# A change to a kernel

A Trainium2 kernel in raw Bass. Each change is traced through the code before it is run; then its result is given, and at the end why.

## The inputs

From the reference program:

~~~python
kernel_name = 'mk_cond_resid_d4_seqx_r4_9c0c0f'
~~~

The reference program's inputs, by name, type and shape:

~~~text
x: float32 [32, 64, 512]
itok_B_1_198: int32 [32]
itok_B_0_3: int32 [32]
itok_B_0_6: int32 [32]
itok_Bx257_0_4111: int32 [32, 257]
itok_B_37_3939: int32 [32]
L0_cond_weights: float32 [200, 64, 64]
L1_cond_W_base: float32 [512, 512]
L1_cond_Wt: float32 [512, 512]
L1_cond_A: float32 [4, 16, 512]
L1_cond_B_w: float32 [4, 512, 16]
L1_cond_Wp: float32 [512, 512]
L1_cond_scaling: float32 [4]
L2_cond_W: float32 [512, 512]
L2_cond_A: float32 [8, 16, 512]
L2_cond_Bm: float32 [8, 512, 16]
L2_cond_scalings: float32 [8]
L3_cond_Wq: float32 [512, 512]
L3_cond_Wk: float32 [256, 512]
L3_cond_Wv: float32 [256, 512]
L3_cond_Wo: float32 [512, 512]
L3_cond_q_norm_scale: float32 [64]
L3_cond_k_norm_scale: float32 [64]
L3_cond_k_blocks: float32 [4112, 4, 16, 64]
L3_cond_v_blocks: float32 [4112, 4, 16, 64]
~~~

## The kernel

This version passes the check below. Parts that the changes do not touch are left out, as marked.

~~~python
from contextlib import ExitStack
import numpy as np
import concourse.bass as bass
from concourse import mybir
F32 = mybir.dt.float32
F32R = mybir.dt.float32r
ARENA = 26880
I32 = mybir.dt.int32
U32 = mybir.dt.uint32
ALU = mybir.AluOpType
ACT = mybir.ActivationFunctionType
AX = mybir.AxisListType
NB, T, D, HD = 32, 64, 512, 64
# ... lines 14 to 31 left out
def _columns(table, widths):
    at = 0
    for name, w in widths:
        table[name] = (at, at + w)
        at += w
    return at
NCF = _columns(CF, [("ident", 128), ("band", 320), ("iotac", 256), ("la", 160), ("lb", 160), ("iota16", 16),
                    ("eps", 1), ("inv", 32), ("t", 1), ("e", 1), ("e64", 1), ("m16", 1), ("val", 1), ("m16b", 1), ("valb", 1)])
NCI = _columns(CI, [("cond", 16), ("kvtok", 16), ("idx1", 32), ("idx2", 32), ("kvall", 32), ("kvw", 1),
                    ("c", 1), ("b257", 1)])
# ... lines 42 to 53 stand in the diff
        if G == 1:
            front += [(("io",), 4), (("spA",), 6), (("spB",), 7), (("bw",), 5)]
        for p in range(4 * G, 4 * G + 4):
            front += [(("kv", p), 4 + p % 4)]
            if p == 5:
                front += [(("kill",), 3)]
        if G < NG - 1:
            front += [(("x1", G + 1, fc), fc) for fc in range(4)]
        front += [(("q", p), p % 4 + (4 if G < NG - 1 else 0)) for p in range(4 * G, 4 * G + 4)]
# ... lines 63 to 74 left out
    table, times = {}, [0] * 8
    for key, bank in front:
        table[key] = (bank, times[bank])
        times[bank] += 1
    for banks, uses in (((0, 1), score + [("f", NPAIR - 1)]), ((4, 5, 6, 7), turned), ((2,), outs), ((3,), wide)):
        for i, key in enumerate(uses):
            bank = banks[i % len(banks)]
            table[key] = (bank, times[bank])
# ... lines 83 to 96 stand in the diff
    ctx = ExitStack()
    with ctx:
        S = {name: ctx.enter_context(nc.semaphore("s_" + name)) for name in SEMS}
        def sb(name, shape, dt=F32):
            return ctx.enter_context(nc.sbuf_tensor(name, shape, dt))
        psum = [ctx.enter_context(nc.psum_tensor(f"ps{i}", [128, 512], F32)) for i in range(8)]
        PS = _banks()
        def at_(*key):
            return psum[PS[key][0]]
        def bank(*key):
            return S[f"b{PS[key][0]}"]
        def out_of(*key):
            return S[f"b{PS[key][0]}"], PS[key][1] + 1
        cf = sb("cf", [128, NCF])
        ci = sb("ci", [128, NCI], I32)
        fs = sb("fs", [128, NFS])
        def c(name, p0=0, p1=128):
            a, b = CF[name]
            return cf[p0:p1, a:b]
# ... lines 116 to 118 left out
        def f(name, p0=0, p1=128):
            a, b = FS[name]
            return fs[p0:p1, a:b]
        ident = c("ident")
# ... lines 123 to 125 left out
        cache = nc.sbuf_base
        KVo = sb("KVo", [128, RO, 4, 512])
        at = sb("at", [128, 4, 64])
        bt = sb("bt", [128, 4, 64])
        mk1 = sb("mk1", [128, 32])
        mk2 = sb("mk2", [128, 32])
        w0i = sb("w0i", [128, 16], I32)
        sq = sb("sq", [128, 2, 512])
        yy = sb("yy", [128, 512])
        t1 = sb("t1", [128, 512])
# ... lines 136 to 138 left out
        nt = sb("nt", [128, 2, 512])
        nq = sb("nq", [128, 2, 512])
# ... lines 141 to 143 left out
        io = sb("io", [128, 2, 32], U32)
# ... lines 145 to 155 left out
        d12 = halves("d12", 0, [128, 4, 512])
        x1 = halves("x1", 4096, [128, 4, 512])
        x3 = halves("x3", 8192, [128, 4, 512])
        wkv = halves("wkv", 12288, [128, 4, 512])
        u1 = halves("u1", 16384, [128, 4, 128])
        u12 = halves("u12", 17408, [128, 4, 128])
        v12 = halves("v12", 18432, [128, 512])
        vu = halves("vu", 19456, [128, 128])
        v2 = halves("v2", 19712, [128, 512])
        zs = place("zs", 20736, [128, 512], F32R)
        z2 = halves("z2", 21248, [128, 512])
        v1T = place("v1T", 22272, [128, 4, 128])
        wq = halves("wq", 22784, [128, 4, 512])
        wor = [place("wora", 0, [128, 2, 512]), place("worb", 6656, [128, 2, 512])]
        wo = halves("wo", 1024, [128, 4, 512])
# ... lines 171 to 185 left out
        wt = x3T[:, :, 1024:1536]
        wp = slot(0)
# ... lines 188 to 190 left out
        d2r = slot(2)
        last = slot(3).rearrange("p a n -> p (a n)")
        w0 = last[:, 0:1024].rearrange("p (a b n) -> p a b n", a=2, b=4)
        u2r = last[:, 1024:1536].rearrange("p (k n) -> p k n", k=4)
        v2r = last[:, 1536:2048]
# ... lines 196 to 198 left out
        tmq = slot(2).rearrange("p a n -> p (a n)")
        E = tmp[0:32, 0:672].rearrange("p (i b) -> p i b", b=32)
        r336 = tmp[0:32, 672:1008]
        w336 = tmp[0:32, 1008:1344]
        CA = tmp[:, 1344:1504]
        CB = tmp[0:32, 1504:1664]
        MA = nc.alloc_sbuf_tensor_at("MA", [128, 672], F32R, offset=cache + 4 * 4096)
        MB = nc.alloc_sbuf_tensor_at("MB", [32, 672], F32R, offset=cache + 4 * 4768)
        idx = x3T[:, 3, 512:1024]
        rows = tmp[0:32, 1664:1920]
        win = tmq[0:32, 1344:1664]
        wine = tmq[0:32, 1664:1984]
        small = sb("small", [128, 160])
        ti = sb("ti", [128, 24], I32)
        blk = sb("blk", [32, 21], I32)
        kvf = small[:, 0:1]
        rf = small[:, 1:2]
        oh = small[0:32, 2:18]
        blkf = small[0:32, 18:39]
        bwA = small[:, 39:40]
        bwB = small[0:32, 40:41]
        tA = small[:, 41:57]
        vA = small[:, 57:73]
        gA = small[:, 73:89]
# ... lines 223 to 231 stand in the diff
        QJ = [("q", p, 8 * (p // 4) + p % 4 + 4) for p in PAIRS]
        LATE = (12, 13, 14, 15)
        def late_part(b):
            a, part_ = divmod(b - 2, 4)
            return (LATE[a], part_) if 0 <= a < 4 else (None, 0)
        def pair_out(b):
            p, u = divmod(b - 3, 2)
            return (p, u) if 0 <= p < NPAIR else (None, 0)
        ALL = slice(None)
        def part(t, *ix):
# ... lines 242 to 249 stand in the diff
            def empty(*key):
                b, n = PS[key]
                if n:
                    pe.wait_ge(S[f"b{b}"], n)
                return psum[b]
            def three(ps, w, x, start, stop):
                mm(ps, w[1], x[0], start=start, stop=False)
                mm(ps, w[0], x[1], start=False, stop=False)
                return mm(ps, w[0], x[0], start=False, stop=stop)
            def layer0(G):
                pe.wait_ge(S["x"], 16 * (G + 1))
                pe.wait_ge(S["w0"], G + 1)
                for fc in range(4):
                    ps = empty("x1", G, fc)
                    for p in range(4):
                        ins = mm(ps[:, p * 128:(p + 1) * 128], xs[:, p, fc * 128:(fc + 1) * 128], w0[:, G % 2, p, :],
# ... lines 266 to 287 stand in the diff
                    for i in range(4):
                        ps = empty("d12", i) if j == 0 else at_("d12", i)
# ... lines 290 to 307 stand in the diff
                    ins = mm(ps[:, 0:128], v1T[:, j, :], u2r[:, j, :], start=(j == 0), stop=(j == 3))
                ins.then_inc(S["vu"])
# ... lines 310 to 316 stand in the diff
                ins.then_inc(S["z1"])
                ps = empty("z2", G)
                if G == 0:
                    pe.wait_ge(*out_of("u12"))
                for k in range(4):
                    three(ps[:, :], part(u12, ALL, k, ALL), part(x1, ALL, k, ALL), k == 0, False)
            def ranks_low(G):
                ps = at_("z2", G)
                if G == 0:
                    pe.wait_ge(S["vuc"], 1)
# ... lines 327 to 341 stand in the diff
                if G == 0 and o == 0:
                    pe.wait_ge(S["v12c"], 1)
                mm(ps[:, :], v12[1][:, C], zs[:, :], start=False, stop=False)
                mm(ps[:, :], v12[0][:, C], zs[:, :], start=False, stop=False)
            def second(G, o):
                C = slice(o * 128, o * 128 + 128)
                if o == 0:
                    if G == 0:
                        pe.wait_ge(S["v2c"], 1)
                    pe.wait_ge(S["z2c"], G + 1)
                three(at_("x3", G, o)[:, :], part(v2, ALL, C), part(z2, ALL, ALL), False, True).then_inc(S["x3"])
            def kv(p):
                G = p // 4
                C = slice((p % 4) * 128, (p % 4) * 128 + 128)
# ... lines 356 to 367 left out
                ins.then_inc(S["kv"])
            def q(p):
                C = slice((p % 4) * 128, (p % 4) * 128 + 128)
# ... lines 371 to 374 left out
            def qt(p):
# ... lines 376 to 381 left out
                ins.then_inc(S["qt"])
            def index_old():
# ... lines 384 to 387 left out
                ins.then_inc(S["io"])
            def index_spread():
# ... lines 390 to 396 left out
                mm(ps[0:32, 8:9], E[:, 20, :], ones[:, 0:1], start=True, stop=True).then_inc(S["bw"])
            def index_kill():
                pe.wait_ge(S["cross"], 1)
                ps = empty("kill")
                mm(ps[:, 0:16], CA[:, 0:128], vA, start=True, stop=False)
                mm(ps[:, 0:16], CB[:, 0:128], vB, start=False, stop=True)
                mm(ps[0:32, 16:32], CA[:, 128:160], vA, start=True, stop=False)
                mm(ps[0:32, 16:32], CB[:, 128:160], vB, start=False, stop=True).then_inc(S["kill"])
# ... lines 405 to 416 stand in the diff
                ps = empty("winT")
                for j in range(2):
                    tr(ps[:, j * 32:(j + 1) * 32], wine[:, j * 128:(j + 1) * 128], i32)
                tr(ps[0:64, 64:96], wine[:, 256:320], i32).then_inc(S["winT"])
            pe.wait_ge(S["plain"], 1)
            for w in (512, 512, 256):
                mm(psum[0][:, 0:w], nt[:, 0, 0:128], nt[:, 0, 0:w], start=True, stop=True)
# ... lines 424 to 445 stand in the diff
                if G == 0:
                    pe.wait_ge(S["wkv"], 1)
                if G == 1:
                    index_old()
                    index_spread()
                for p in range(4 * G, 4 * G + 4):
                    kv(p)
# ... lines 453 to 456 left out
                if G == 0:
                    pe.wait_ge(S["wqc"], 1)
# ... lines 459 to 475 left out
            def scores(j):
                b, gp = j // 2, j % 2
                p, h = b // 2, b % 2
                if j % 4 == 0:
                    pe.wait_ge(*out_of("qt", p))
                pe.wait_ge(*out_of("kt", b, gp))
                ps = (empty("s", 2 * j), empty("s", 2 * j + 1))
                C = slice(gp * 256 + h * 128, gp * 256 + h * 128 + 128)
# ... lines 484 to 494 left out
            def values(j):
# ... lines 496 to 503 left out
                for c_, val in enumerate(vals):
                    for g2 in range(2):
                        g = 2 * gp + g2
                        m = 2 * j + (g2 if c_ < 2 else 1)
                        ins = mm(ps[g2 * 64:g2 * 64 + 64, gp * 128:gp * 128 + 128], val[:, g * 64:g * 64 + 64],
                                 PT[:, m % RT, c_ * 128:(c_ + 1) * 128], start=(c_ == 0), stop=(c_ == 2),
                                 skip_group_check=True)
# ... lines 511 to 557 left out
        def _(act):
            copy = nc.scalar.copy
            def x1c(G):
                for fc in range(4):
                    act.wait_ge(S["x1"], 4 * G + fc + 1)
                    copy(x1[0][:, fc, :], at_("x1", G, fc)[:, :]).then_inc(S["x1h"])
            def square(kind, p, i):
                w = 256 if kind == "k" else 512
                act.wait_ge(S["kv" if kind == "k" else "q"], p + 1)
                if i >= 2:
                    act.wait_ge(S["ssum"], i - 1)
                nc.scalar.square(sq[:, i % 2, 0:w], at_("kv" if kind == "k" else "q", p)[:, 0:w]).then_inc(S["sq"])
            def aside(p):
                act.wait_ge(S["q"], p + 1)
                copy(qraw[p - LATE[0]][:, :], at_("q", p)[:, :]).then_inc(bank("q", p))
            def root(kind, p, i):
                act.wait_ge(S["ssum"], i + 1)
                r = ss[:, i % 4, 0:4 if kind == "k" else 8]
                nc.scalar.activation(r, r, ACT.Sqrt, bias=c("eps")).then_inc(S["root"])
            def new_v(p):
                act.wait_ge(S["turned"], p + 1)
                if p >= 2:
                    act.wait_ge(S[f"n{p % 2}"], 16 * (p // 2))
                copy(nt[:, p % 2, 256:512], at_("kv", p)[:, 256:512]).then_inc(bank("kv", p))
# ... lines 582 to 592 stand in the diff
            act.wait_ge(S["wqr"], 16)
            for k in range(4):
                copy(wq[0][:, k, :], wqr[:, k, :]).then_inc(S["wqh"])
            act.wait_ge(S["ang"], 1)
            nc.scalar.activation(sc[:, 0, :], sq[:, 0, :], ACT.Sin)
            nc.scalar.activation(sc[:, 1, :], yy[:, :], ACT.Sin).then_inc(S["sincos"])
            act.wait_ge(S["sincos"], 1)
            def split_wo(i):
                act.wait_ge(S[f"wor{i}"], 16)
                copy(wo[0][:, 2 * i, :], wor[i][:, 0, :])
                copy(wo[0][:, 2 * i + 1, :], wor[i][:, 1, :]).then_inc(S["woh"])
            for G in range(NG):
                for o in range(4):
                    act.wait_ge(S["x3"], 4 * G + o + 1)
                    copy(x3[0][:, o, :], at_("x3", G, o)[:, :]).then_inc(S["x3h"])
                    copy(x3T[:, o, G * 512:(G + 1) * 512], at_("x3", G, o)[:, :]).then_inc(bank("x3", G, o))
# ... lines 609 to 628 left out
            def qtc(p):
                act.wait_ge(S["qt"], p + 1)
                if p >= RQ:
                    act.wait_ge(S["s"], 8 * (p - RQ) + 8)
                if p == 1:
                    act.wait_ge(S["wo"], 2)
                copy(qT[:, p % RQ, :], at_("qt", p)[:, :]).then_inc(bank("qt", p))
# ... lines 636 to 686 left out
        def _(dve):
            v = nc.vector
            steps = [0]
            def mark(ins):
                steps[0] += 1
                ins.then_inc(S["vstep"])
                return steps[0]
            def step(ins):
                dve.wait_ge(S["vstep"], mark(ins))
# ... lines 696 to 699 left out
            def go(chain, n):
                for _ in range(n):
                    next(chain, None)
            v.memset(nt[:, 0, :], 1.0).then_inc(S["plain"])
            def with_identity(k):
# ... lines 705 to 708 left out
                v.tensor_tensor(o2, o2, ident, ALU.add).then_inc(S["d12i"])
            dve.wait_ge(S["id"], 16)
            with_identity(0)
            dve.wait_ge(S["ci"], 16)
# ... lines 713 to 715 left out
            v.tensor_tensor(w0i[:, :], w0i[:, :], cint("c").to_broadcast([128, 16]), ALU.add).then_inc(S["w0i"])
            v.tensor_tensor(ti[:, 2:3], ti[:, 0:1], cint("b257"), ALU.add).then_inc(S["ti"])
            for k in range(1, 4):
                with_identity(k)
                if k == 1:
                    cleared = mark(v.memset(w0[:, :, :, :], 0.0))
                    v.memset(ones[:, :], 1.0).then_inc(S["ones"])
            dve.wait_ge(S["cf"], 16)
            dve.wait_ge(S["vstep"], cleared)
# ... lines 725 to 729 left out
            def blockdiag(G):
                dve.wait_ge(S[f"stage{G}"], 64)
                if G >= 2:
                    dve.wait_ge(S["x1"], 4 * (G - 2) + 4)
                for h in range(2):
                    a = slice(h * 64, h * 64 + 64)
                    idb = c("ident", h * 64, h * 64 + 64)[:, a]
                    ins = v.tensor_tensor(w0[a, G % 2, :, a], stage(G)[a, :, :],
                                          idb.unsqueeze(1).to_broadcast([64, 4, 64]), ALU.add)
                ins.then_inc(S["w0"])
            def low_half(t, ix, src):
                return v.tensor_tensor(t[1][ix], src, t[0][ix], ALU.subtract)
            def x1l(G):
                for fc in range(4):
                    dve.wait_ge(S["x1h"], 4 * G + fc + 1)
                    low_half(x1, (ALL, fc, ALL), at_("x1", G, fc)[:, :]).then_inc(bank("x1", G, fc))
            def lows(high, t, raw):
                for k in range(4):
                    dve.wait_ge(S[high], k + 1)
                    ins = v.tensor_tensor(t[1][:, k, :], raw[:, k, :], t[0][:, k, :], ALU.subtract)
                return ins
            dve.wait_ge(S["fs"], 16)
            for n, nm in enumerate(("qs", "ks")):
                s2 = f(nm).rearrange("p (a b) -> p a b", a=2)
                v.tensor_scalar(gg[:, 2 * n, :, :], s2, 1.0, 8.0, ALU.add, ALU.mult)
# ... lines 755 to 767 stand in the diff
                    yield from lag(v.tensor_scalar(m_, n_, MAGIC, None, ALU.add))
                    yield from lag(v.tensor_scalar(n_, m_, -MAGIC, None, ALU.add))
                    yield from lag(v.scalar_tensor_tensor(dst, n_, -C1, A, ALU.mult, ALU.add))
                    yield from lag(v.scalar_tensor_tensor(m_, n_, -C2, dst, ALU.mult, ALU.add))
                    yield from lag(v.scalar_tensor_tensor(dst, n_, -C3, m_, ALU.mult, ALU.add))
                    if off:
                        yield from lag(v.tensor_scalar(dst, dst, float(np.pi / 2), None, ALU.add))
                    yield from lag(v.tensor_scalar(dst, dst, 3.1415925, -3.1415925, ALU.min, ALU.max))
# ... lines 776 to 808 stand in the diff
                yield from lag(v.scalar_tensor_tensor(r336.rearrange("p (i o) -> p i o", o=16),
                                                      blkf.unsqueeze(2).to_broadcast([32, 21, 16]), 16.0,
                                                      c("iota16", 0, 32).unsqueeze(1).to_broadcast([32, 21, 16]), ALU.mult, ALU.add))
                v.tensor_tensor(E, blkf.unsqueeze(2).to_broadcast([32, 21, 32]),
                                c("ident", 0, 32)[:, 0:32].unsqueeze(1).to_broadcast([32, 21, 32]), ALU.mult).then_inc(S["E"])
                yield from lag(v.tensor_scalar(rows, r336[:, 0:256], oh[:, 0:1], None, ALU.mult))
                for k in range(1, 16):
                    yield from lag(v.scalar_tensor_tensor(rows, r336[:, k:k + 256], oh[:, k:k + 1], rows, ALU.mult, ALU.add))
# ... lines 817 to 824 left out
            def match():
                dve.wait_ge(S["bw"], 1)
                v.tensor_copy(bwA, at_("bw")[:, 0:1])
                v.tensor_copy(bwB, at_("bw")[0:32, 8:9]).then_inc(bank("bw"))
                dve.wait_ge(*out_of("bw"))
                a, b_ = at_("spA"), at_("spB")
                v.tensor_scalar(MA[:, 0:320], a[:, 0:320], bwA, None, ALU.is_equal)
                v.tensor_scalar(MB[:, 0:320], a[0:32, 0:320], bwB, None, ALU.is_equal).then_inc(bank("spA"))
                v.tensor_scalar(MA[:, 320:672], b_[:, 0:352], bwA, None, ALU.is_equal)
                v.tensor_scalar(MB[:, 320:672], b_[0:32, 0:352], bwB, None, ALU.is_equal).then_inc(S["spread"])
                v.scalar_tensor_tensor(CA, b_[:, 192:352], bwA, c("la"), ALU.is_equal, ALU.mult).then_inc(S["spread"])
                v.scalar_tensor_tensor(CB, b_[0:32, 192:352], bwB, c("lb", 0, 32), ALU.is_equal, ALU.mult).then_inc(bank("spB"))
                dve.wait_ge(*out_of("spB"))
                v.tensor_copy(kvf, rf).then_inc(S["cross"])
            def survive():
                dve.wait_ge(S["kill"], 1)
                ps = at_("kill")
                step(v.tensor_scalar(tA, ps[:, 0:16], 0.0, None, ALU.is_equal))
                v.tensor_scalar(tB, ps[0:32, 16:32], 0.0, None, ALU.is_equal).then_inc(bank("kill"))
# ... lines 844 to 851 stand in the diff
                    w = min(320, 336 - k)
                    yield from lag(v.scalar_tensor_tensor(win[:, 0:w], w336[:, k:k + w], oh[:, k:k + 1], win[:, 0:w], ALU.mult,
                                                          ALU.add))
                yield from lag(v.tensor_scalar(wine, win, 0.0, SKIP, ALU.is_equal, ALU.mult))
                v.scalar_tensor_tensor(wine, win, -1.0, wine, ALU.add, ALU.add).then_inc(S["wine"])
            def indices():
                dve.wait_ge(S["winT"], 1)
                ps = at_("winT")
# ... lines 860 to 862 left out
                v.tensor_copy(inw[64:128, :], pr[:, 1, :]).then_inc(bank("winT"))
            def masked_rank(s, G, mk):
                dve.wait_ge(S[s], G + 1)
                v.tensor_tensor(t1[:, :].rearrange("p (b t) -> p b t", b=8),
                                at_(s, G)[:, :].rearrange("p (b t) -> p b t", b=8),
                                mk[:, 8 * G:8 * G + 8].unsqueeze(2).to_broadcast([128, 8, 64]), ALU.mult).then_inc(bank(s, G))
                dve.wait_ge(*out_of(s, G))
            def z1c(G):
                masked_rank("z1", G, mk1)
                step(v.tensor_copy(zs[:, :], t1[:, :]))
                v.tensor_tensor(zs[64:128, :], t1[64:128, :], zs[64:128, :], ALU.subtract).then_inc(S["z1c"])
            def z2c(G):
                masked_rank("z2", G, mk2)
                step(v.tensor_copy(z2[0][:, :], t1[:, :]))
                v.tensor_tensor(z2[1][:, :], t1[:, :], z2[0][:, :], ALU.subtract).then_inc(S["z2c"])
# ... lines 878 to 886 left out
            def scale(kind, p, i):
# ... lines 888 to 891 left out
                scaled(8, at_("q", p), r).then_inc(bank("q", p))
                dve.wait_ge(*out_of("q", p))
            def late_q(p, i, piece, half):
                C, H = slice(half * 256, half * 256 + 256), slice(half * 4, half * 4 + 4)
# ... lines 896 to 905 left out
                if piece == 1:
                    dve.wait_ge(S["scaled"], 2 * (p - LATE[0]) + 2)
                    dve.wait_ge(S["tr"], i + 1)
                    ins = v.tensor_tensor(o1[:, H, :, :], y[:, H, :, :],
# ... lines 910 to 912 left out
                if piece == 2:
                    ins = v.tensor_tensor(o2[:, :, half, :], y[:, :, 1 - half, :],
# ... lines 915 to 917 left out
                if piece == 3:
                    dve.wait_ge(S["straight"], p + 1)
                    dve.wait_ge(S["crossed"], p + 1)
                    dve.wait_ge(S[f"nq{p % 2}"], 16 * (p // 2))
                    ins = v.tensor_tensor(nq[:, p % 2, C], t1[:, C], t2[:, C], ALU.add)
                    if half:
                        ins.then_inc(S["qr"])
            def rotate_q(kind, p, i):
                dve.wait_ge(S["tr"], i + 1)
                v.tensor_tensor(t1[:, :].rearrange("p (h a d) -> p h a d", a=2, d=32),
                                yy[:, :].rearrange("p (h a d) -> p h a d", a=2, d=32),
                                tr_[:, i % RW, 0, :, :].unsqueeze(1).to_broadcast([128, 8, 2, 32]), ALU.mult).then_inc(S["straight"])
            def add_q(p):
                dve.wait_ge(S["straight"], p + 1)
                dve.wait_ge(S["crossed"], p + 1)
                if p >= 2:
                    dve.wait_ge(S[f"nq{p % 2}"], 16 * (p // 2))
                v.tensor_tensor(nq[:, p % 2, :], t1[:, :], t2[:, :], ALU.add).then_inc(S["qr"])
            def key_job(kind, p, i):
# ... lines 937 to 940 left out
                dve.wait_ge(S["tr"], i + 1)
# ... lines 942 to 951 left out
                step(v.reciprocal(r, r))
                if p >= 2:
                    dve.wait_ge(S[f"n{p % 2}"], 16 * (p // 2))
                v.tensor_tensor(nt[:, p % 2, 0:256].rearrange("p (h d) -> p h d", d=64),
                                yy[:, 0:256].rearrange("p (h d) -> p h d", d=64),
                                r.unsqueeze(2).to_broadcast([128, 4, 64]), ALU.mult).then_inc(S["kr"])
            def lows_wo(i):
# ... lines 959 to 969 stand in the diff
                if G == 0:
                    chain = cache_rows()
                if G == 1:
# ... lines 973 to 980 stand in the diff
                go(chain, 99)
                if G == 1:
                    dve.wait_ge(S["io"], 1)
                    v.tensor_copy(io[:, :, :].rearrange("p a b -> p (a b)"), at_("io")[:, 0:64]).then_inc(bank("io"))
                    match()
                for p in range(4 * G, 4 * G + 4):
                    key_job(*KJ[p])
# ... lines 988 to 1009 left out
            def maskb(b):
                at = 64 * (b % 2)
# ... lines 1012 to 1019 left out
            dve.wait_ge(S["qt"], 1)
            v.tensor_copy(qT[:, 0, :], at_("qt", 0)[:, :]).then_inc(bank("qt", 0))
            reduce(*QJ[LATE[3]])
            dve.wait_ge(S["kt"], 2)
            v.tensor_copy(ks[:, 0, 1, 0:384], at_("kt", 0, 1)[:, 0:384]).then_inc(bank("kt", 0, 1))
# ... lines 1025 to 1090 left out
        def _(pool):
            g = nc.gpsimd
            off = bass.IndirectOffsetOnAxis
            def low_x3(G, o):
                pool.wait_ge(*out_of("x3", G, o))
                g.tensor_tensor(x3[1][:, o, :], x3T[:, o, G * 512:(G + 1) * 512], x3[0][:, o, :], ALU.subtract).then_inc(S["x3l"])
            def crossed(kind, p, i):
# ... lines 1098 to 1100 left out
                pool.wait_ge(S["tr"], i + 1)
                pool.wait_ge(*out_of("q", p))
# ... lines 1103 to 1105 left out
            def turns(kind, p, i):
# ... lines 1107 to 1111 left out
                for a in range(2):
                    ins = g.tensor_tensor(tr_[:, i % RW, a, :, :], sc[:, 1 - a, 32 * p:32 * p + 32].unsqueeze(1).to_broadcast([128, 2, 32]),
                                          gg[:, (0 if kind == "q" else 2) + a, :, :], ALU.mult)
                ins.then_inc(S["tr"])
            def staged(p):
                G = p // 4
                g.indirect_dma_start(stage(G)[:, p % 4, :], None, W0[:, :],
                                     off(ap=w0i[:, p:p + 1].bitcast(U32), axis=0)).then_inc(S[f"stage{G}"], 16)
            pool.wait_ge(S["w0i"], 1)
            for p in range(4):
                staged(p)
# ... lines 1123 to 1129 stand in the diff
                b, i = divmod(n, 4)
                event, count = (("s", 4 * b + 2), ("s", 4 * b + 4), ("kt", 2 * b + 4), ("pt", 4 * b + 4))[i]
                pool.wait_ge(S[event], count)
            def old(p):
                if p >= RO:
                    pool.wait_ge(S["pv"], 4 * (p - RO) + 4)
                for h in range(2):
                    for c_ in range(2):
# ... lines 1138 to 1140 left out
                        g.indirect_dma_start(KVo[:, p % RO, h * 2 + c_, :], None, KV[:, :],
                                             off(ap=io[:, c_, b:b + 1], axis=0)).then_inc(S[f"old{p % RO}{h}{c_}"], 16)
            pool.wait_ge(S["sincos"], 1)
            for G in range(NG):
                if G == 3:
                    pool.wait_ge(S["winT"], 1)
                    pool.wait_ge(S["wqc"], 1)
# ... lines 1148 to 1156 left out
                if G == 1:
                    pool.wait_ge(*out_of("io"))
                    pool.wait_ge(S["wkv"], 1)
                    old(0)
                if G == 2:
                    pool.wait_ge(S["x1"], 16)
                    pool.wait_ge(S["v2c"], 1)
# ... lines 1164 to 1168 left out
            pool.wait_ge(S["kv"], 13)
            g.tensor_copy(mask[:, 0, 256:320], c("band")[:, 256:320])
            g.tensor_copy(mask[:, 1, 0:64], c("band")[:, 256:320]).then_inc(S["mask0"])
            pool.wait_ge(*out_of("winT"))
# ... lines 1173 to 1195 left out
        @block.sync
        def _(sp):
            d = nc.sync.dma_start
            d(d1r[:, 0, :], WB[:, 0, :]).then_inc(S["wb0"], 16)
            d(d2r[:, 0, :], W2[:, 0, :]).then_inc(S["w20"], 16)
            d(ident, CFD[:, 0:128]).then_inc(S["id"], 16)
            d(ci[:, :], CID[:, :]).then_inc(S["ci"], 16)
            for k in range(1, 4):
# ... lines 1204 to 1218 stand in the diff
            for G in range(NG):
                if G + 1 < NG:
                    sp.wait_ge(S["x1"], 4 * G + 4)
                    d(xs, X[:, G + 1, :, :]).then_inc(S["x"], 16)
                if G == 3:
                    sp.wait_ge(S["x3"], 16)
                    d(wor[0][:, :, :], WO[:, 0:2, :]).then_inc(S["wor0"], 16)
                    d(wor[1][:, :, :], WO[:, 2:4, :]).then_inc(S["wor1"], 16)
                    for p in range(2):
                        sp.wait_ge(S[f"nq{p}"], 16)
                        d(ql[:, p, :], SCRQ[p * 128:(p + 1) * 128, :]).then_inc(S[f"ql{p}"], 16)
                for p in range(4 * G, 4 * G + 4):
                    sp.wait_ge(S["kr"], p + 1)
                    sp.wait_ge(*out_of("kv", p))
                    d(SCR[p * 128:(p + 1) * 128, :], nt[:, p % 2, :]).then_inc(S[f"n{p % 2}"], 16)
                for p in range(4 * G, min(4 * G + 4, LATE[0])):
                    sp.wait_ge(S["qr"], p + 1)
                    d(SCRQ[p * 128:(p + 1) * 128, :], nq[:, p % 2, :]).then_inc(S[f"nq{p % 2}"], 16)
            def load_q(p):
                if p >= 2:
                    sp.wait_ge(S["qt"], p - 1)
                sp.wait_ge(S[f"nq{p % 2}"], 16 * (p // 2 + 1))
                d(ql[:, p % 2, :], SCRQ[p * 128:(p + 1) * 128, :]).then_inc(S[f"ql{p % 2}"], 16)
            def new_values(p):
                sp.wait_ge(S[f"new{p % 4}"], 16 * (p // 4 + 1))
                if p >= 4:
                    sp.wait_ge(S["pv"], 4 * (p - 4) + 4)
# ... lines 1246 to 1249 left out
            sp.wait_ge(S["vzero"], 1)
# ... lines 1251 to 1253 left out
            for p in PAIRS:
                sp.wait_ge(*out_of("f", p))
                d(out[p * 128:(p + 1) * 128, :], Fo[:, p % 2, :]).then_inc(S[f"out{p % 2}"], 16)
                if p in (1, 3, 5, 7):
                    late = LATE[p // 2]
                    sp.wait_ge(S["qr"], late + 1)
                    d(SCRQ[late * 128:(late + 1) * 128, :], nq[:, late % 2, :]).then_inc(S[f"nq{late % 2}"], 16)
# ... lines 1261 to 1266 left out
def _constants():
    cf = np.zeros((128, NCF), np.float32)
    ci = np.zeros((128, 2), np.int32)
# ... lines 1270 to 1284 left out
    half = np.float32(10000.0) ** (np.arange(32, dtype=np.float32) / np.float32(32))
# ... lines 1286 to 1296 left out
def _layout(i):
    a = {k: np.asarray(v) for k, v in i.items()}
    cf, cc = _constants()
    cond, i1, i2, kv = (a[k].astype(np.int32) for k in ("itok_B_1_198", "itok_B_0_3", "itok_B_0_6", "itok_B_37_3939"))
    ci = np.zeros((128, NCI), np.int32)
# ... lines 1302 to 1314 left out
    fs = np.zeros((128, NFS), np.float32)
    fs[:, FS["qs"][0]:FS["qs"][1]] = a["L3_cond_q_norm_scale"][None, :]
    fs[:, FS["ks"][0]:FS["ks"][1]] = a["L3_cond_k_norm_scale"][None, :]
    fs[:, FS["s1"][0]] = np.tile(np.repeat(a["L1_cond_scaling"], 16), 2)
# ... lines 1319 to 1322 left out
    at = np.clip(np.arange(257)[:, None] - 16 + np.arange(21)[None, :], 0, 256)
# ... lines 1324 to 1326 left out
    wo = a["L3_cond_Wo"].T.reshape(2, 2, 2, 64, 512).transpose(0, 2, 1, 3, 4).reshape(512, 512)
# ... lines 1328 to 1366 left out
~~~

## The check

Each version is built for the chip and then run in the instruction-level simulator with its race detector on. The run must end, and the outputs must be finite and agree with the reference within bounds. A version can fail by a data race, a semaphore race, a deadlock, NaN or inf, wrong values, a read of memory that it has not written, or a refusal by the build. The simulator fills memory that was never written with NaN and refuses most reads of bytes that still belong to an earlier tile.

## Change 1, to the kernel above

~~~diff
--- before.py
+++ after.py
@@ -42,12 +42,13 @@
 FS = {}
 NFS = _columns(FS, [("qs", 64), ("ks", 64), ("s1", 1), ("s2", 1)])
 def _banks():
-    front = [(("d12", 0), 4), (("u12",), 3), (("d12", 1), 5), (("d12", 2), 6), (("d12", 3), 7)]
-    front += [(("x1", 0, fc), fc) for fc in range(4)] + [(("u1",), 4), (("vt",), 5), (("v12",), 6), (("vu",), 7)]
+    front = [(("d12", 0), 4), (("d12", 1), 5), (("d12", 2), 6), (("d12", 3), 7)]
+    front += [(("x1", 0, fc), fc) for fc in range(4)]
+    front += [(("uv",), 4), (("u12",), 5), (("uvT",), 6), (("v12",), 7), (("vu",), 3)]
     for G in range(NG):
         front += [(("z1", G), 4), (("z2", G), 5)]
         if G == 2:
-            front += [(("win",), 6)]
+            front += [(("win",), 6), (("winB",), 7)]
         if G == 3:
             front += [(("winT",), 6)]
         front += [(("x3", G, o), o) for o in range(4)]
@@ -83,14 +84,14 @@
             times[bank] += 1
     return table
 SEMS = (
-    "x1", "u1", "vt", "d12", "u12", "v12", "vu", "z1", "z2", "x3", "kv", "q", "qt", "io", "bw", "kill", "win", "winT",
+    "x1", "uv", "uvT", "d12", "u12", "v12", "vu", "z1", "z2", "x3", "kv", "q", "qt", "io", "bw", "kill", "win", "winB", "winT",
     "kt", "s", "pt", "pv", "f",
     "x1h", "u1h", "d12h", "u12h", "wkvh", "wqh", "sincos", "sq", "root", "woh", "exp", "oth",
-    "plain", "vstep", "w0i", "ti", "ones", "w0", "d12i", "v12c", "vuc", "wkv", "wqc", "wo", "v2c", "z1c", "z2c",
+    "plain", "vstep", "w0i", "ti", "ones", "w0", "d12i", "v1c", "v12c", "vuc", "wkv", "wqc", "wo", "v2c", "z1c", "z2c",
     "E", "rows", "cross", "alive", "spread", "wine", "inw", "ang", "ssum", "turned", "straight", "scaled", "kr", "qr", "norm",
     "tr", "x3h", "x3l", "crossed", "vzero", "vz0", "vz1", "vz2", "vz3", "mask0",
     "b0", "b1", "b2", "b3", "b4", "b5", "b6", "b7",
-    "ci", "cf", "id", "fs", "x", "stage0", "stage1", "stage2", "stage3", "blk", "wt", "at", "wp", "bt", "u2r", "v2r",
+    "ci", "cf", "id", "fs", "x", "stage0", "stage1", "stage2", "stage3", "blk", "factors", "u2r", "v2r",
     "wb0", "wb1", "wb2", "wb3", "w20", "w21", "w22", "w23", "wqr", "wkr", "wor0", "wor1", "n0", "n1", "nq0", "nq1", "ql0", "ql1", "out0", "out1", "new0", "new1", "new2", "new3",
 ) + tuple(f"{k}{s}{h}{c}" for k in ("old", "patch") for s in range(RO) for h in range(2) for c in range(2))
 def program(nc, X, W0, WB, WT, AT, BT, WP, W2, A2, V2D, WQKV, WO, KV, TBL, CFD, CID, FSD, SCR, SCRQ, out):
@@ -223,9 +224,10 @@
         tB = small[0:32, 89:105]
         vB = small[0:32, 105:121]
         gB = small[0:32, 121:137]
-        VA = sb("VA", [128, 16], F32R)
         ones = sb("ones", [32, 128])
-        VB = sb("VB", [32, 16], F32R)
+        VA = nc.alloc_sbuf_tensor_at("VA", [128, 3, 64], F32R, offset=cache + 4 * (3 * 2048 + 1024))
+        VB = nc.alloc_sbuf_tensor_at("VB", [32, 3, 64], F32R, offset=cache + 4 * (3 * 2048 + 1024 + 192))
+        winS = tmq[0:64, 1664:1888]
         block = ctx.enter_context(nc.Block())
         PAIRS = range(NPAIR)
         KJ = [("k", p, 8 * (p // 4) + p % 4) for p in PAIRS]
@@ -242,8 +244,9 @@
             return tuple(a[ix] for a in t)
         def own(t, odd):
             return t.rearrange("p (g e d) -> p g e d", e=2, d=64)[:, :, odd, :]
-        def twice(key):
-            return at_(key)[:, 0:256].rearrange("p (a n) -> p a n", n=64).unsqueeze(2).to_broadcast([128, 4, 2, 64])
+        def twice(i):
+            return (at_("uvT")[:, :].rearrange("p (a s n) -> p a s n", s=2, n=64)[:, :, i, :].unsqueeze(2)
+                    .to_broadcast([128, 4, 2, 64]))
         @block.tensor
         def _(pe):
             mm, tr = nc.tensor.matmul, nc.tensor.transpose
@@ -266,22 +269,18 @@
                                  start=True, stop=True)
                     ins.then_inc(S["x1"])
             def factors():
-                pe.wait_ge(S["wp"], 16)
-                pe.wait_ge(S["bt"], 16)
-                ps = empty("vt")
+                pe.wait_ge(S["factors"], 64)
+                ps = empty("uv")
+                for j in range(4):
+                    mm(ps[0:64, :], bt[:, j, :], wp[:, j, :], start=(j == 0), stop=(j == 3), skip_group_check=True)
+                    ins = mm(ps[64:128, :], at[:, j, :], wt[:, j, :], start=(j == 0), stop=(j == 3), skip_group_check=True)
+                ins.then_inc(S["uv"])
+            def factors_turned():
+                pe.wait_ge(*out_of("uv"))
+                ps = empty("uvT")
                 for i in range(4):
-                    for j in range(4):
-                        ins = mm(ps[:, i * 64:(i + 1) * 64], wp[:, j, i * 128:(i + 1) * 128], bt[:, j, :],
-                                 start=(j == 0), stop=(j == 3))
-                ins.then_inc(S["vt"])
-                pe.wait_ge(S["wt"], 16)
-                pe.wait_ge(S["at"], 16)
-                ps = empty("u1")
-                for i in range(4):
-                    for j in range(4):
-                        ins = mm(ps[:, i * 64:(i + 1) * 64], wt[:, j, i * 128:(i + 1) * 128], at[:, j, :],
-                                 start=(j == 0), stop=(j == 3))
-                ins.then_inc(S["u1"])
+                    ins = tr(ps[:, i * 128:(i + 1) * 128], nt[:, 1, i * 128:(i + 1) * 128], ident)
+                ins.then_inc(S["uvT"])
             def products():
                 for j in range(4):
                     pe.wait_ge(S["d12i"], j + 1)
@@ -290,18 +289,23 @@
                         ins = mm(ps[:, :], d1r[:, j, i * 128:i * 128 + 128], d2r[:, j, :], start=(j == 0), stop=(j == 3))
                         if j == 3:
                             ins.then_inc(S["d12"])
+            def products_u(half):
                 pe.wait_ge(S["u2r"], 16)
-                ps = empty("u12")
-                for i in range(4):
+                ps = empty("u12") if half == 0 else at_("u12")
+                for i in (2 * half, 2 * half + 1):
                     C = slice(i * 128, i * 128 + 128)
                     for j in range(4):
                         ins = mm(ps[:, C], d1r[:, j, C], u2r[:, j, :], start=(j == 0), stop=(j == 3))
-                ins.then_inc(S["u12"])
+                if half:
+                    ins.then_inc(S["u12"])
             def products_low():
-                pe.wait_ge(*out_of("vt"))
+                pe.wait_ge(S["v1c"], 1)
                 ps = empty("v12")
                 for j in range(4):
-                    ins = mm(ps[:, :], v1T[:, j, :], d2r[:, j, :], start=(j == 0), stop=(j == 3))
+                    for h in range(2):
+                        R = slice(64 * h, 64 * h + 64)
+                        ins = mm(ps[R, 0:256], v1T[:, j, R], d2r[:, j, 256 * h:256 * h + 256], start=(j == 0), stop=(j == 3),
+                                 skip_group_check=True)
                 ins.then_inc(S["v12"])
                 ps = empty("vu")
                 for j in range(4):
@@ -310,7 +314,7 @@
             def ranks(G):
                 ps = empty("z1", G)
                 if G == 0:
-                    pe.wait_ge(*out_of("u1"))
+                    pe.wait_ge(*out_of("uvT"))
                 for k in range(4):
                     pe.wait_ge(*out_of("x1", G, k))
                     ins = three(ps[:, :], part(u1, ALL, k, ALL), part(x1, ALL, k, ALL), k == 0, k == 3)
@@ -327,15 +331,13 @@
                 pe.wait_ge(S["z1c"], G + 1)
                 mm(ps[:, :], vu[1][:, :], zs[:, :], start=False, stop=False)
                 mm(ps[:, :], vu[0][:, :], zs[:, :], start=False, stop=True).then_inc(S["z2"])
-            def dense(G, o, beside=()):
+            def dense(G, o):
                 C = slice(o * 128, o * 128 + 128)
                 if G == 0 and o == 0:
                     pe.wait_ge(*out_of("d12", 3))
                 ps = empty("x3", G, o)
                 for k in range(4):
                     three(ps[:, :], part(d12, ALL, k, C), part(x1, ALL, k, ALL), k == 0, False)
-                    next(beside, None)
-                    next(beside, None)
             def first(G, o):
                 C = slice(o * 128, o * 128 + 128)
                 ps = at_("x3", G, o)
@@ -405,12 +407,17 @@
             def index_win():
                 pe.wait_ge(S["alive"], 1)
                 ps = empty("win")
-                for i in range(21):
-                    mm(ps[0:32, i * 16:(i + 1) * 16], MA[:, i * 32:(i + 1) * 32], VA[:, :], start=True, stop=False)
-                    ins = mm(ps[0:32, i * 16:(i + 1) * 16], MB[:, i * 32:(i + 1) * 32], VB[:, :], start=False, stop=True)
-                    if i == 20:
-                        ins.then_inc(S["win"])
-                    yield
+                for t in range(3):
+                    C = slice(t * 224, t * 224 + 224)
+                    mm(ps[0:64, 0:224], VA[:, t, :], MA[:, C], start=(t == 0), stop=False)
+                    ins = mm(ps[0:64, 0:224], VB[:, t, :], MB[:, C], start=False, stop=(t == 2))
+                ins.then_inc(S["win"])
+            def index_win_turned():
+                pe.wait_ge(*out_of("win"))
+                ps = empty("winB")
+                for i in range(7):
+                    ins = tr(ps[0:32, i * 64:(i + 1) * 64], winS[:, i * 32:(i + 1) * 32], c("ident", 0, 64)[:, 0:64])
+                ins.then_inc(S["winB"])
             def index_winT():
                 pe.wait_ge(S["wine"], 1)
                 i32 = c("ident", 0, 32)[:, 0:32]
@@ -424,22 +431,28 @@
             products()
             layer0(0)
             factors()
+            products_u(0)
+            factors_turned()
+            products_u(1)
             products_low()
             for G in range(NG):
                 ranks(G)
-                beside = iter(index_win() if G == 2 else ())
+                if G == 2:
+                    index_win()
                 if G == 3:
                     index_winT()
-                dense(G, 0, beside)
-                dense(G, 1, beside)
+                dense(G, 0)
+                dense(G, 1)
                 ranks_low(G)
                 first(G, 0)
                 first(G, 1)
-                dense(G, 2, beside)
+                dense(G, 2)
                 first(G, 2)
                 second(G, 0)
                 second(G, 1)
-                dense(G, 3, beside)
+                dense(G, 3)
+                if G == 2:
+                    index_win_turned()
                 first(G, 3)
                 second(G, 2)
                 second(G, 3)
@@ -582,11 +595,13 @@
             for i in range(4):
                 act.wait_ge(S["d12"], i + 1)
                 copy(d12[0][:, i, :], at_("d12", i)[:, :]).then_inc(S["d12h"])
+            x1c(0)
+            act.wait_ge(S["uv"], 1)
+            copy(nt[:, 1, :], at_("uv")[:, :]).then_inc(bank("uv"))
+            act.wait_ge(S["v1c"], 1)
+            copy(u1[0][:, :, :].rearrange("p a (b n) -> p a b n", b=2), twice(1)).then_inc(S["u1h"])
             act.wait_ge(S["u12"], 1)
             copy(u12[0][:, :, :].rearrange("p a b -> p (a b)"), at_("u12")[:, :]).then_inc(S["u12h"])
-            x1c(0)
-            act.wait_ge(S["u1"], 1)
-            copy(u1[0][:, :, :].rearrange("p a (b n) -> p a b n", b=2), twice("u1")).then_inc(S["u1h"])
             act.wait_ge(S["wkr"], 16)
             for k in range(4):
                 copy(wkv[0][:, k, :], wkr[:, k, :]).then_inc(S["wkvh"])
@@ -755,13 +770,13 @@
                 v.tensor_scalar(gg[:, 2 * n + 1, 0, :], s2[:, 1, :], 1.0, -8.0, ALU.add, ALU.mult)
                 mark(v.tensor_scalar(gg[:, 2 * n + 1, 1, :], s2[:, 0, :], 1.0, 8.0, ALU.add, ALU.mult))
             def angles():
-                ang = t1[:, :].rearrange("p (a d) -> p a d", a=16)
+                ang = nq[:, 0, :].rearrange("p (a d) -> p a d", a=16)
                 kvg = t2[:, 0:16]
                 yield from lag(v.tensor_copy(kvg, cint("kvtok")))
                 yield from lag(v.tensor_scalar(kvg, kvg, c("t"), None, ALU.add))
                 yield from lag(v.tensor_tensor(ang, kvg.unsqueeze(2).to_broadcast([128, 16, 32]),
                                                c("inv").unsqueeze(1).to_broadcast([128, 16, 32]), ALU.mult))
-                A = t1[:, :]
+                A = nq[:, 0, :]
                 n_, m_ = idx[:, :], t2[:, :]
                 for dst, off in ((sq[:, 0, :], 0.0), (yy[:, :], 0.25)):
                     yield from lag(v.tensor_scalar(n_, A, float(1.0 / TWO_PI), off, ALU.mult, ALU.add))
@@ -776,33 +791,42 @@
                 v.tensor_copy(nmx[:, 0:1], dst[:, 0:1]).then_inc(S["ang"])
                 dve.wait_ge(S["ang"], 1)
             chain = angles()
-            go(chain, 4)
             blockdiag(0)
             go(chain, 4)
             for i in range(4):
                 dve.wait_ge(S["d12h"], i + 1)
                 low_half(d12, (ALL, i, ALL), at_("d12", i)[:, :]).then_inc(bank("d12", i))
+            x1l(0)
+            dve.wait_ge(S["uvT"], 1)
+            v.tensor_copy(v1T[:, :, :].rearrange("p a (b n) -> p a b n", b=2), twice(0)).then_inc(S["v1c"])
+            dve.wait_ge(S["u1h"], 1)
+            u = [t[:, :, :].rearrange("p a (b n) -> p a b n", b=2) for t in u1]
+            v.tensor_tensor(u[1], twice(1), u[0], ALU.subtract).then_inc(bank("uvT"))
             dve.wait_ge(S["u12h"], 1)
             v.tensor_tensor(u12[1][:, :, :].rearrange("p a b -> p (a b)"), at_("u12")[:, :],
                             u12[0][:, :, :].rearrange("p a b -> p (a b)"), ALU.subtract).then_inc(bank("u12"))
-            x1l(0)
-            dve.wait_ge(S["vt"], 1)
-            v.tensor_copy(v1T[:, :, :].rearrange("p a (b n) -> p a b n", b=2), twice("vt")).then_inc(bank("vt"))
-            dve.wait_ge(S["u1h"], 1)
-            u = [t[:, :, :].rearrange("p a (b n) -> p a b n", b=2) for t in u1]
-            v.tensor_tensor(u[1], twice("u1"), u[0], ALU.subtract).then_inc(bank("u1"))
-            go(chain, 99)
-            dve.wait_ge(S["v2r"], 16)
-            step(v.tensor_scalar(v2r, v2r, f("s2"), None, ALU.mult))
-            step(v.tensor_copy(v2[0][:, :], v2r))
-            v.tensor_tensor(v2[1][:, :], v2r, v2[0][:, :], ALU.subtract).then_inc(S["v2c"])
-            def scaled_halves(key, cols, t, sem):
-                dve.wait_ge(S[key], 1)
-                v.tensor_scalar(t1[:, 0:cols], at_(key)[:, 0:cols], f("s1"), None, ALU.mult).then_inc(bank(key))
+            def scaled_halves(key, raw, t, sem):
                 dve.wait_ge(*out_of(key))
-                step(v.tensor_copy(t[0][:, :], t1[:, 0:cols]))
-                v.tensor_tensor(t[1][:, :], t1[:, 0:cols], t[0][:, :], ALU.subtract).then_inc(S[sem])
+                step(v.tensor_copy(t[0][:, :], raw))
+                v.tensor_tensor(t[1][:, :], raw, t[0][:, :], ALU.subtract).then_inc(S[sem])
                 dve.wait_ge(S[sem], 1)
+            def scaled_v12():
+                dve.wait_ge(S["v12"], 1)
+                for h in range(2):
+                    for to in range(2):
+                        ins = v.tensor_scalar(yy[64 * to:64 * to + 64, 256 * h:256 * h + 256],
+                                              at_("v12")[64 * h:64 * h + 64, 0:256], f("s1", 64 * h, 64 * h + 64), None, ALU.mult)
+                ins.then_inc(bank("v12"))
+                scaled_halves("v12", yy[:, :], v12, "v12c")
+            def scaled_vu():
+                dve.wait_ge(S["vu"], 1)
+                v.tensor_scalar(yy[:, 0:128], at_("vu")[:, 0:128], f("s1"), None, ALU.mult).then_inc(bank("vu"))
+                scaled_halves("vu", yy[:, 0:128], vu, "vuc")
+            def scaled_v2():
+                dve.wait_ge(S["v2r"], 16)
+                step(v.tensor_scalar(v2r, v2r, f("s2"), None, ALU.mult))
+                step(v.tensor_copy(v2[0][:, :], v2r))
+                v.tensor_tensor(v2[1][:, :], v2r, v2[0][:, :], ALU.subtract).then_inc(S["v2c"])
             def cache_rows():
                 dve.wait_ge(S["blk"], 16)
                 yield from lag(v.tensor_copy(blkf, blk[:, :]))
@@ -844,8 +868,11 @@
                 dve.wait_ge(*out_of("kill"))
                 mark(v.tensor_tensor(tA, tA, vA, ALU.mult))
                 step(v.tensor_tensor(tB, tB, vB, ALU.mult))
-                v.tensor_tensor(VA[:, :], tA, gA, ALU.mult)
-                v.tensor_tensor(VB[:, :], tB, gB, ALU.mult).then_inc(S["alive"])
+                dve.wait_ge(S["vstep"], lists)
+                for t in range(3):
+                    v.tensor_tensor(VA[:, t, 16 * t:16 * t + 16], tA, gA, ALU.mult)
+                    ins = v.tensor_tensor(VB[:, t, 16 * t:16 * t + 16], tB, gB, ALU.mult)
+                ins.then_inc(S["alive"])
             def winners():
                 yield from lag(v.tensor_scalar(win, w336[:, 0:320], oh[:, 0:1], None, ALU.mult))
                 for k in range(1, 16):
@@ -959,11 +986,15 @@
                 dve.wait_ge(S["woh"], i + 1)
                 v.tensor_tensor(wo[1][:, 2 * i, :], wor[i][:, 0, :], wo[0][:, 2 * i, :], ALU.subtract)
                 v.tensor_tensor(wo[1][:, 2 * i + 1, :], wor[i][:, 1, :], wo[0][:, 2 * i + 1, :], ALU.subtract).then_inc(S["wo"])
-            scaled_halves("v12", 512, v12, "v12c")
-            scaled_halves("vu", 128, vu, "vuc")
+            scaled_v12()
+            scaled_vu()
             z1c(0)
+            scaled_v2()
             blockdiag(1)
             z2c(0)
+            go(chain, 99)
+            v.memset(VA[:, :, :].bitcast(F32), 0.0)
+            lists = mark(v.memset(VB[:, :, :].bitcast(F32), 0.0))
             lows("wkvh", wkv, wkr).then_inc(S["wkv"])
             lows("wqh", wq, wqr).then_inc(S["wqc"])
             for G in range(NG):
@@ -973,8 +1004,12 @@
                     chain = writers()
                 if G == 2:
                     dve.wait_ge(S["win"], 1)
-                    v.tensor_copy(w336, at_("win")[0:32, 0:336]).then_inc(bank("win"))
-                    dve.wait_ge(*out_of("win"))
+                    v.tensor_copy(winS, at_("win")[0:64, 0:224]).then_inc(bank("win"))
+                    dve.wait_ge(S["winB"], 1)
+                    v.tensor_copy(w336.rearrange("p (t i o) -> p i t o", t=3, o=16),
+                                  at_("winB")[0:32, 0:448].rearrange("p (i n) -> p i n", n=64)[:, :, 0:48]
+                                  .rearrange("p i (t o) -> p i t o", o=16)).then_inc(bank("winB"))
+                    dve.wait_ge(*out_of("winB"))
                     chain = winners()
                 if G == 3:
                     indices()
@@ -1123,7 +1158,7 @@
             pool.wait_ge(S["ti"], 1)
             g.indirect_dma_start(blk[:, :], None, TBL[:, :],
                                  off(ap=ti[0:32, 2:3].bitcast(U32), axis=0)).then_inc(S["blk"], 16)
-            for p, event in zip(range(4, 8), ("u12", "vt", "u1", "v12")):
+            for p, event in zip(range(4, 8), ("uv", "u12", "v12", "vu")):
                 pool.wait_ge(S[event], 1)
                 staged(p)
             def turn_of(n):
@@ -1204,15 +1239,15 @@
                 d(d1r[:, k, :], WB[:, k, :]).then_inc(S[f"wb{k}"], 16)
                 d(d2r[:, k, :], W2[:, k, :]).then_inc(S[f"w2{k}"], 16)
             d(cf[:, 128:NCF], CFD[:, 128:NCF]).then_inc(S["cf"], 16)
-            d(u2r, A2[:, :, :]).then_inc(S["u2r"], 16)
             d(xs, X[:, 0, :, :]).then_inc(S["x"], 16)
             d(fs[:, :], FSD[:, :]).then_inc(S["fs"], 16)
-            d(wp, WP[:, :, :]).then_inc(S["wp"], 16)
-            d(bt[:, :, :], BT[:, :, :]).then_inc(S["bt"], 16)
-            d(wt, WT[:, :, :]).then_inc(S["wt"], 16)
-            d(at[:, :, :], AT[:, :, :]).then_inc(S["at"], 16)
+            d(wp, WP[:, :, :]).then_inc(S["factors"], 16)
+            d(bt[:, :, :], BT[:, :, :]).then_inc(S["factors"], 16)
+            d(wt, WT[:, :, :]).then_inc(S["factors"], 16)
+            d(at[:, :, :], AT[:, :, :]).then_inc(S["factors"], 16)
+            d(u2r, A2[:, :, :]).then_inc(S["u2r"], 16)
             d(v2r, V2D[:, :]).then_inc(S["v2r"], 16)
-            sp.wait_ge(S["vt"], 1)
+            sp.wait_ge(S["uv"], 1)
             d(wkr, WQKV[:, :, 512:1024]).then_inc(S["wkr"], 16)
             sp.wait_ge(S["vu"], 1)
             d(wqr, WQKV[:, :, 0:512]).then_inc(S["wqr"], 16)
~~~

### Trace

1. The diff, in order.
 - `_banks`: u1/vt become `uv` (bank 4) and `uvT` (6); u12 moves to 5, v12 to 7, vu to 3; `winB` is added on 7.
 - `SEMS`: uv, uvT, winB, v1c and factors are added; u1, vt, wt, at, wp and bt go.
 - `VA`/`VB` become [.,3,64] at fixed offsets; `winS` and `twice(i)` are new.
 - PE: factors, factors_turned, products_u, products_low, index_win and index_win_turned; `beside` is removed.
 - ACT: uv is copied into `nt[:, 1, :]`; u1 and u12 move.
 - DVE: `angles` uses nq, `go(chain, 99)` comes later, the scaled_* helpers and list memsets are new, survive and the win copy change.
 - Pool pacing events and SP load order change.

2. Bank counts. Bank 4: d12(0) is use 0, uv use 1, z1(0) use 2. `empty("uv")` waits b4>=1, and the ACT copy raises b4 to 2. Bank 5: d12(1), u12, z2(0). Bank 6: d12(2), uvT, then kv(2). Bank 7: d12(3), v12, then kv(3). Bank 3: x1(0,3), vu, x3(0,3). Each new tenant has one release: uv by ACT; uvT, u12, v12 and vu by DVE. PE issues each bank's tenants in table order. The counts agree.

3. Startup cycle? PE runs products, layer0(0), factors, products_u(0), then waits b4>=2. ACT reaches the uv copy after the d12 copies and x1c(0), which need only products and layer0. DVE runs blockdiag(0), the d12 lows, x1l(0), then waits uvT. PE turns the factors, DVE raises v1c, ACT copies u1, and DVE subtracts and releases. u12 follows, after products_u(1). No wait points backwards.

4. Factor arithmetic. `bt[:, j, :]` (64 columns) against `wp[:, j, :]` (512) fills ps[0:64,:]; at/wt fills ps[64:128,:]. Their accumulation groups interleave in one bank, so could one start clear the other? The Trainium skill's PSUM page makes the zero region bank × quadrants written; quadrants 0-1 and 2-3 are disjoint. Transpose i puts V in columns i*128..+63 and U in +64..127. `twice(0)` takes V and `twice(1)` takes U, each [128,4,2,64]. Correct.

5. uvT readers: DVE copies v1T and raises v1c; ACT waits v1c, copies and raises u1h; DVE waits u1h. The two engines never read bank 6 together. `nt[:, 1, :]` is next written for key 1. DVE has waited uvT by then, and ACT waited v1c, which follows uvT. Ordered.

6. v12: for h=0,1, v1T columns 64h..64h+63 meet d2r columns 256h..256h+255 and write ps[64h.., 0:256]. v1T holds V twice, so both halves are right. DVE writes four blocks of yy, at partitions 64*to and columns 256h. s1 is tiled twice, so its half at 64h is equal. The PSUM input and the scalar start at the same partition. The last write releases bank 7, and `scaled_halves` waits b7>=2. Before vu overwrites yy, DVE waits v12c. Closed.

7. Paused chain: after `go(chain, 4)`, A lives in `nq[:, 0, :]`, and t2 and idx may be live. What runs in between writes t1, yy and zs, not nq, t2 or idx; the moved A is exactly what lets masked_rank use t1. add_q(0), the next writer of nq[:,0], is DVE after the chain. ACT waits ang later than before, but z1c(0), z2c(0), v12c, vuc and v2c need nothing that ACT does after ang. blockdiag(1) needs stage1, whose pacing events uv, u12, v12 and vu all occur before it. No cycle.

8. Early DMA: wkr now waits uv, which precedes products_u and its reads of d1r. Does wkr share bytes with d1r? Its binding is left out. Pool waits wkv before old(0) writes slot 0, which points to slot 0, the home of wp; uv marks the last wp read. Likewise staged(4) now follows uv rather than u12, and the place of stage(1) is left out. No printed line shows an overlap with d1r.

9. VA occupies cache words 7168..7359 and VB 7360..7551, inside u2r (7168..7679) and short of v2r (7680). u2r's last reader is the vu product; DVE waits vu in scaled_vu before the memsets. survive waits `lists`, the mark on the second memset, and the first precedes it in DVE's strict queue. The three diagonal blocks are written before alive.

10. These bytes are also in KVo slot 3. Could a cache gather overwrite the lists before index_win reads them? Pool at G=2 waits x1>=16. That count comes from layer0(3), which the bank table places after x3(2), so after index_win. The skill's tensor page says matmuls complete in program order. The list reads are finished by then. Closed for the gathers behind that wait.

11. Window values. For t=0, VA column block 0..15 meets MA columns 0..223, i=0..6; for t=1, 16..31 meets 224..447; for t=2, 32..47 meets 448..671. Rows 48..63 are zero. Row 16t+o, column i*32+b goes through winS, and seven transposes give column i*64+16t+o at partition b. The copy to (t i o) yields index (7t+i)*16+o, the old layout. Start falls at t=0 only and stop on VB at t=2. All 336 values are covered, and 7*64=448 columns fit the bank.

12. winS (tmq 1664..1887) overlaps wine (1664..1983). DVE waits winB before winners() starts, so the transposes have read it. MA and MB end at 1344. The old wqr use has ended if it is in this slot, because DVE itself ran those lows, behind its waits on `wqh`, and its later waits on its own `vstep`, such as those of `step` in `survive`, cover them.

13. winB cycle? DVE at G=2 holds at winB until PE passes dense(2,3), which needs second(2,0) and hence z2c(2). The lines placing z2c(2) are left out. z1c(0) and z2c(0) both stand before the loop, so iteration 1 should carry the pair for G=2. z1c(2) certainly did, since the old win increment (21 steps at 8 per dense) fell in dense(2,2), after ranks_low. The pattern gives no cycle, though z2c is inferred.

14. Legality: the list memset goes through `.bitcast(F32)` while the matmuls read F32R. Could the builder want the zeros produced as F32R? The Trainium skill does not say, and zero is exact in either form. Transposing 64 partitions takes a 64×64 identity. The rest is VectorE and ScalarE reading PSUM, which is allowed. Factors DMAs share one semaphore, but the only wait is for all 64.

15. Weighing: no fault is certain. The riskiest new access is the lists inside u2r and slot 3, closed by `dve.wait_ge(S["vu"], 1)` before and the x1>=16 wait after. Residual risk lies in the hidden aliases, z2c(2) and the bitcast. The forecast is a pass.

Verdict before the run: it passes the check (chance of passing: 71 in 100).

### Result

The version passed the check. It also gave the right result on a Trainium2 chip.

## Why change 1 passed

A near version failed with a data race:

~~~text
RaceCondition: Single-core race (core 0)
WRITE(nt) without proper synchronization with prior op READ(nt) which is PE instruction #2, but this WRITE is only synchronized with PE instructions through #0.
Prior Instruction I-102 :  PE Matmult out=[dt.float32@ps0_set:[[512, 128], [1, 512]]] in=[dt.float32@nt_set:[[1024, 128], [1, 512]], dt.float32@nt_set:[[1024, 128], [1, 128]]] start_tensor_calc=True stop_tensor_calc=True tile_size=(128, 128) tile_position=(0, 0) 
[cut]
~~~

From that version to this one:

~~~diff
--- before.py
+++ after.py
@@ -771,5 +771,5 @@
                 mark(v.tensor_scalar(gg[:, 2 * n + 1, 1, :], s2[:, 0, :], 1.0, 8.0, ALU.add, ALU.mult))
             def angles():
-                ang = nt[:, 0, :].rearrange("p (a d) -> p a d", a=16)
+                ang = nq[:, 0, :].rearrange("p (a d) -> p a d", a=16)
                 kvg = t2[:, 0:16]
                 yield from lag(v.tensor_copy(kvg, cint("kvtok")))
@@ -777,5 +777,5 @@
                 yield from lag(v.tensor_tensor(ang, kvg.unsqueeze(2).to_broadcast([128, 16, 32]),
                                                c("inv").unsqueeze(1).to_broadcast([128, 16, 32]), ALU.mult))
-                A = nt[:, 0, :]
+                A = nq[:, 0, :]
                 n_, m_ = idx[:, :], t2[:, :]
                 for dst, off in ((sq[:, 0, :], 0.0), (yy[:, :], 0.25)):
~~~

The easiest place to break was the scratch for `angles`. The chain now stays paused while `masked_rank` writes `t1`, so the angles had to leave `t1`. This version puts them in `nq[:, 0, :]`; the first other printed write of `nq` is `add_q`, on the same DVE queue after `go(chain, 99)`.

The near version used `nt[:, 0, :]`. PE's warm-up matmuls read exactly those bytes: `mm(psum[0][:, 0:w], nt[:, 0, 0:128], nt[:, 0, 0:w], ...)`. Their wait on `plain` orders the memset before the reads. Nothing orders those reads before DVE's write of the angles. The message gives that pair's reader: PE Matmult I-102 with a 512-column moving operand from `nt`, while the WRITE is synchronized only through PE instruction #0. The writer is likely the `ang` multiplication, the first write there; the message names only `nt`.

The deciding rule comes from the message: a write needs synchronization with a prior read on another engine. In the passing version ACT's new `nt[:, 1, :]` copy uses the other slot and waits `uv`, which PE raises after the warm-ups. The lists in `u2r` are a second tight reuse, held by the wait on `vu`.

The trace in hindsight. The forecast was right, but the place that broke the near version was only half examined. Step 7 decided it: it showed that `nq[:, 0, :]` is untouched during the pause, but did not mention the warm-up reads of `nt[:, 0, :]`.

Step 7 is false in "What runs in between writes t1, yy and zs": the printed code also writes `d12`, `x1`, `v1T`, `u1`, `u12`, `v12`, `vu`, `z2`, `v2`, `v2r` and `w0`. It also left unsaid that `yy` is the chain's own second `dst`; how far four `next` calls go depends on the left-out `lag`.

Step 8 (`d1r`, `stage(1)`) and step 13 (`z2c(2)`) rested on left-out lines, and step 14 left the bitcast open. The pass settles these doubts for the check, and the chip run gave the right result.

To carry over. When a change moves scratch into a buffer of another purpose, list every earlier reader of those exact bytes on other engines, warm-up matmuls included, and find the wait that orders each before the new write.
